# Deeper rings for the FFN hidden tiles, and the layer-1 softmax normalisation moved from GpSimd to the Vector engine

A Trainium2 kernel in raw Bass, reviewed for correctness before it was run.

## The reference

~~~python
import numpy as np
import jax
import jax.numpy as jnp
def _softmax(x, axis=-1):
    return jax.nn.softmax(x, axis=axis)
def _gelu(x):
    return jax.nn.gelu(x, approximate=True)
def _silu(x):
    return jax.nn.silu(x)
def _sigmoid(x):
    return jax.nn.sigmoid(x)
def _layernorm(x, axis=-1, eps=1e-05):
    m = jnp.mean(x, axis=axis, keepdims=True)
    v = jnp.var(x, axis=axis, keepdims=True)
    return (x - m) / jnp.sqrt(v + eps)
def _scatter_add(tgt, idx, src, axis=0):
    return tgt.at[idx].add(src)
def _segment_sum(src, seg, n):
    return jax.ops.segment_sum(src, seg, n)
kernel_name = 'mk_xattn_ffn_d2_seqx_r8_e19464'
def setup_inputs(seed: int=0):
    np.random.seed(seed)
    _w = jnp.asarray
    def _rec_inputs():
        import jax
        import jax.numpy as jnp
        _rk = jax.random.key(seed)
        x = 4.136e-05 + 0.9999 * jax.random.normal(jax.random.fold_in(_rk, 1), (2, 512, 128), jnp.float32)
        _lenS = 512 - jax.random.randint(jax.random.fold_in(_rk, 7), (2,), 0, max(1, 512 // 4) + 1, jnp.int32)
        _lenS2 = 32 - jax.random.randint(jax.random.fold_in(_rk, 8), (2,), 0, max(1, 32 // 4) + 1, jnp.int32)
        _ctx_1024P = jax.random.normal(jax.random.fold_in(_rk, 11), (2, 16, 128), jnp.float32)
        _ctx_1024c = jax.random.dirichlet(jax.random.fold_in(_rk, 511), 0.3 * jnp.ones((16,), jnp.float32), (2, 32))
        _ctx_1024t = jnp.einsum('bsk,bkd->bsd', _ctx_1024c, _ctx_1024P)
        _ctx_1024t = _ctx_1024t * jax.lax.rsqrt(jnp.mean(jnp.square(_ctx_1024t)) + 1e-12) * 0.953939
        ctx_1024 = 7.22013e-05 + 1.00017 * (_ctx_1024t + 0.3 * jax.random.normal(jax.random.fold_in(_rk, 611), (2, 32, 128), jnp.float32))
        _validS = jnp.arange(512)[None, :] < _lenS[:, None]
        _validS2 = jnp.arange(32)[None, :] < _lenS2[:, None]
        _causal = jnp.tril(jnp.ones((512, 512), dtype=bool))
        mask_BxS2_bk1 = jnp.broadcast_to(_validS2[:, :], (2, 32))
        mask_BxS2_bk0 = jnp.logical_not(jnp.broadcast_to(_validS2[:, :], (2, 32)))
        return (x, ctx_1024, mask_BxS2_bk1, mask_BxS2_bk0)
    x, ctx_1024, mask_BxS2_bk1, mask_BxS2_bk0 = _rec_inputs()
    def _L0_xattn_setup():
        import jax, jax.numpy as jnp
        import numpy as np
        B, S, T, D, H = (4, 256, 256, 128, 16)
        HD = D // H
        key = jax.random.key(seed)
        ks = jax.random.split(key, 7)
        src = jax.random.normal(ks[0], (B, S, D), dtype=jnp.float32)
        tgt = jax.random.normal(ks[1], (B, T, D), dtype=jnp.float32)
        attention_mask = jax.random.bernoulli(ks[2], 0.9, (B, S))
        scale = 1.0 / np.sqrt(D)
        Wq = jax.random.normal(ks[3], (D, D), dtype=jnp.float32) * scale
        Wk = jax.random.normal(ks[4], (D, D), dtype=jnp.float32) * scale
        Wv = jax.random.normal(ks[5], (D, D), dtype=jnp.float32) * scale
        Wo = jax.random.normal(ks[6], (D, D), dtype=jnp.float32) * scale
        return {'src': src, 'tgt': tgt, 'attention_mask': attention_mask, 'Wq': Wq, 'Wk': Wk, 'Wv': Wv, 'Wo': Wo}
    _L0_xattn_all = _L0_xattn_setup()
    _L0_xattn_in = {k: v for k, v in _L0_xattn_all.items() if k in ('Wq', 'Wk', 'Wv', 'Wo')}
    del _L0_xattn_all
    def _L0_ffn_setup():
        import jax, jax.numpy as jnp
        import numpy as np
        H = 128
        I = 256
        E = 8
        B, S = (2, 128)
        def _swiglu(x, wg, wu, wd):
            return jax.nn.silu(x @ wg) * (x @ wu) @ wd
        key = jax.random.key(seed)
        ks = jax.random.split(key, 8)
        sc_h = 1.0 / np.sqrt(H)
        sc_i = 1.0 / np.sqrt(I)
        return {'hidden_states': jax.random.normal(ks[0], (B, S, H), jnp.float32), 'gate_w': jax.random.normal(ks[1], (H, E), jnp.float32) * sc_h, 'sh_gate': jax.random.normal(ks[2], (H, I), jnp.float32) * sc_h, 'sh_up': jax.random.normal(ks[3], (H, I), jnp.float32) * sc_h, 'sh_down': jax.random.normal(ks[4], (I, H), jnp.float32) * sc_i, 'rt_gate': jax.random.normal(ks[5], (E, H, I), jnp.float32) * sc_h, 'rt_up': jax.random.normal(ks[6], (E, H, I), jnp.float32) * sc_h, 'rt_down': jax.random.normal(ks[7], (E, I, H), jnp.float32) * sc_i}
    _L0_ffn_all = _L0_ffn_setup()
    _L0_ffn_in = {k: v for k, v in _L0_ffn_all.items() if k in ('gate_w', 'sh_gate', 'sh_up', 'sh_down', 'rt_gate', 'rt_up', 'rt_down')}
    del _L0_ffn_all
    def _L1_xattn_setup():
        import jax, jax.numpy as jnp
        import numpy as np
        NUM_HEADS, NUM_KV, HEAD_DIM, WIDTH = (4, 1, 32, 128)
        MASK_FILL = -2.3819763e+38
        def _apply_rope(x, positions, max_wavelength=10000.0):
            d = x.shape[-1]
            freq_exp = 2.0 / d * jnp.arange(d // 2, dtype=jnp.float32)
            timescale = max_wavelength ** freq_exp
            radians = positions[..., None].astype(jnp.float32) / timescale
            radians = radians[..., None, :]
            sin, cos = (jnp.sin(radians), jnp.cos(radians))
            x1, x2 = jnp.split(x, 2, axis=-1)
            out = jnp.concatenate([x1 * cos - x2 * sin, x2 * cos + x1 * sin], axis=-1)
            return out.astype(x.dtype)
        def _rmsnorm(x, scale):
            var = jnp.mean(jnp.square(x.astype(jnp.float32)), axis=-1, keepdims=True)
            normed = x * jax.lax.rsqrt(var + 1e-06)
            return (normed * (1 + scale)).astype(x.dtype)
        key = jax.random.key(seed)
        ks = jax.random.split(key, 7)
        B, T, S = (8, 64, 256)
        return {'x': jax.random.normal(ks[0], (B, T, WIDTH), jnp.float32), 'mem_seq': jax.random.normal(ks[1], (B, S, WIDTH), jnp.float32), 'mem_mask': jax.random.randint(ks[2], (B, S), 0, 2).astype(bool), 'rms_scale': jax.random.normal(ks[3], (WIDTH,), jnp.float32) * 0.02, 'q_w': jax.random.normal(ks[4], (NUM_HEADS, WIDTH, HEAD_DIM), jnp.float32) / np.sqrt(WIDTH), 'kv_w': jax.random.normal(ks[5], (2, NUM_KV, WIDTH, HEAD_DIM), jnp.float32) / np.sqrt(WIDTH), 'out_w': jax.random.normal(ks[6], (NUM_HEADS, HEAD_DIM, WIDTH), jnp.float32) / np.sqrt(NUM_HEADS * HEAD_DIM)}
    _L1_xattn_all = _L1_xattn_setup()
    _L1_xattn_in = {k: v for k, v in _L1_xattn_all.items() if k in ('rms_scale', 'q_w', 'kv_w', 'out_w')}
    del _L1_xattn_all
    def _L1_ffn_setup():
        import jax, jax.numpy as jnp
        import numpy as np
        B, S, D, E, F, TOP_K = (4, 256, 128, 8, 512, 2)
        key = jax.random.key(seed)
        k0, k1, k2, k3 = jax.random.split(key, 4)
        init = lambda k, shape, fan: (jax.random.normal(k, shape, jnp.float32) / np.sqrt(fan)).astype(jnp.float32)
        return {'x': jax.random.normal(k0, (B, S, D), jnp.float32), 'gate_w': init(k1, (D, E), D), 'w1': init(k2, (E, D, F), D), 'b1': jnp.zeros((E, F), jnp.float32), 'w2': init(k3, (E, F, D), F), 'b2': jnp.zeros((E, D), jnp.float32)}
    _L1_ffn_all = _L1_ffn_setup()
    _L1_ffn_in = {k: v for k, v in _L1_ffn_all.items() if k in ('gate_w', 'w1', 'b1', 'w2', 'b2')}
    del _L1_ffn_all
    return {'x': x, 'ctx_1024': ctx_1024, 'mask_BxS2_bk1': mask_BxS2_bk1, 'mask_BxS2_bk0': mask_BxS2_bk0, 'L0_xattn_Wq': _L0_xattn_in['Wq'], 'L0_xattn_Wk': _L0_xattn_in['Wk'], 'L0_xattn_Wv': _L0_xattn_in['Wv'], 'L0_xattn_Wo': _L0_xattn_in['Wo'], 'L0_ffn_gate_w': _L0_ffn_in['gate_w'], 'L0_ffn_sh_gate': _L0_ffn_in['sh_gate'], 'L0_ffn_sh_up': _L0_ffn_in['sh_up'], 'L0_ffn_sh_down': _L0_ffn_in['sh_down'], 'L0_ffn_rt_gate': _L0_ffn_in['rt_gate'], 'L0_ffn_rt_up': _L0_ffn_in['rt_up'], 'L0_ffn_rt_down': _L0_ffn_in['rt_down'], 'L1_xattn_rms_scale': _L1_xattn_in['rms_scale'], 'L1_xattn_q_w': _L1_xattn_in['q_w'], 'L1_xattn_kv_w': _L1_xattn_in['kv_w'], 'L1_xattn_out_w': _L1_xattn_in['out_w'], 'L1_ffn_gate_w': _L1_ffn_in['gate_w'], 'L1_ffn_w1': _L1_ffn_in['w1'], 'L1_ffn_b1': _L1_ffn_in['b1'], 'L1_ffn_w2': _L1_ffn_in['w2'], 'L1_ffn_b2': _L1_ffn_in['b2']}
def reference(x, ctx_1024, mask_BxS2_bk1, mask_BxS2_bk0, L0_xattn_Wq, L0_xattn_Wk, L0_xattn_Wv, L0_xattn_Wo, L0_ffn_gate_w, L0_ffn_sh_gate, L0_ffn_sh_up, L0_ffn_sh_down, L0_ffn_rt_gate, L0_ffn_rt_up, L0_ffn_rt_down, L1_xattn_rms_scale, L1_xattn_q_w, L1_xattn_kv_w, L1_xattn_out_w, L1_ffn_gate_w, L1_ffn_w1, L1_ffn_b1, L1_ffn_w2, L1_ffn_b2):
    import jax
    import jax.numpy as jnp
    def _L0_xattn_ref(src, tgt, attention_mask, Wq, Wk, Wv, Wo):
        import jax, jax.numpy as jnp
        import numpy as np
        B, S, T, D, H = (4, 256, 256, 128, 16)
        HD = D // H
        b, s, d = src.shape
        t = tgt.shape[1]
        q = (tgt @ Wq.T).reshape(b, t, H, HD).transpose(0, 2, 1, 3)
        k = (src @ Wk.T).reshape(b, s, H, HD).transpose(0, 2, 1, 3)
        v = (src @ Wv.T).reshape(b, s, H, HD).transpose(0, 2, 1, 3)
        scores = jnp.einsum('bhtd,bhsd->bhts', q, k) / np.sqrt(HD)
        mask = attention_mask[:, None, None, :]
        scores = jnp.where(mask, scores, -jnp.inf)
        attn = jax.nn.softmax(scores, axis=-1)
        out = jnp.einsum('bhts,bhsd->bhtd', attn, v)
        out = out.transpose(0, 2, 1, 3).reshape(b, t, d)
        return out @ Wo.T
    def _L0_ffn_ref(hidden_states, gate_w, sh_gate, sh_up, sh_down, rt_gate, rt_up, rt_down):
        import jax, jax.numpy as jnp
        import numpy as np
        H = 128
        I = 256
        E = 8
        B, S = (2, 128)
        def _swiglu(x, wg, wu, wd):
            return jax.nn.silu(x @ wg) * (x @ wu) @ wd
        b, s, h = hidden_states.shape
        x = hidden_states.reshape(-1, h)
        logits = x @ gate_w
        top_val = jnp.max(logits, axis=-1, keepdims=True)
        top_id = jnp.argmax(logits, axis=-1)
        score = jax.nn.sigmoid(top_val)
        xs = x * score
        g = jnp.einsum('th,ehi->eti', xs, rt_gate)
        u = jnp.einsum('th,ehi->eti', xs, rt_up)
        act = jax.nn.silu(g) * u
        y = jnp.einsum('eti,eih->eth', act, rt_down)
        onehot = jax.nn.one_hot(top_id, E, dtype=x.dtype)
        routed = jnp.einsum('eth,te->th', y, onehot)
        shared = _swiglu(x, sh_gate, sh_up, sh_down)
        return (shared + routed).reshape(b, s, h)
    def _L1_xattn_ref(x, mem_seq, mem_mask, rms_scale, q_w, kv_w, out_w):
        import jax, jax.numpy as jnp
        import numpy as np
        NUM_HEADS, NUM_KV, HEAD_DIM, WIDTH = (4, 1, 32, 128)
        MASK_FILL = -2.3819763e+38
        def _apply_rope(x, positions, max_wavelength=10000.0):
            d = x.shape[-1]
            freq_exp = 2.0 / d * jnp.arange(d // 2, dtype=jnp.float32)
            timescale = max_wavelength ** freq_exp
            radians = positions[..., None].astype(jnp.float32) / timescale
            radians = radians[..., None, :]
            sin, cos = (jnp.sin(radians), jnp.cos(radians))
            x1, x2 = jnp.split(x, 2, axis=-1)
            out = jnp.concatenate([x1 * cos - x2 * sin, x2 * cos + x1 * sin], axis=-1)
            return out.astype(x.dtype)
        def _rmsnorm(x, scale):
            var = jnp.mean(jnp.square(x.astype(jnp.float32)), axis=-1, keepdims=True)
            normed = x * jax.lax.rsqrt(var + 1e-06)
            return (normed * (1 + scale)).astype(x.dtype)
        B, S, _ = mem_seq.shape
        T = x.shape[1]
        G = NUM_HEADS // NUM_KV
        xn = _rmsnorm(x, rms_scale)
        mn = _rmsnorm(mem_seq, rms_scale)
        q = jnp.einsum('BTD,NDH->BTNH', xn, q_w)
        kv = jnp.einsum('BSD,cKDH->cBSKH', mn, kv_w)
        k, v = (kv[0], kv[1])
        q_pos = jnp.broadcast_to(jnp.arange(S, T + S), (B, T))
        k_pos = jnp.broadcast_to(jnp.arange(S), (B, S))
        q = _apply_rope(q, q_pos) * HEAD_DIM ** (-0.5)
        k = _apply_rope(k, k_pos)
        q = q.reshape(B, T, NUM_KV, G, HEAD_DIM)
        logits = jnp.einsum('BTKGH,BSKH->BKGTS', q, k, preferred_element_type=jnp.float32)
        masked = jnp.where(mem_mask[:, None, None, None, :], logits, MASK_FILL)
        probs = jax.nn.softmax(masked, axis=-1).astype(x.dtype)
        enc = jnp.einsum('BKGTS,BSKH->BTKGH', probs, v).reshape(B, T, NUM_HEADS, HEAD_DIM)
        return jnp.einsum('BTNH,NHD->BTD', enc, out_w)
    def _L1_ffn_ref(x, gate_w, w1, b1, w2, b2):
        import jax, jax.numpy as jnp
        import numpy as np
        B, S, D, E, F, TOP_K = (4, 256, 128, 8, 512, 2)
        b, s, d = x.shape
        e = gate_w.shape[1]
        xf = x.reshape(-1, d)
        t = xf.shape[0]
        logits = xf @ gate_w
        top_w, top_idx = jax.lax.top_k(logits, TOP_K)
        top_w = jax.nn.softmax(top_w.astype(jnp.float32), axis=-1).astype(x.dtype)
        combine = jnp.zeros((t, e), x.dtype).at[jnp.arange(t)[:, None], top_idx].add(top_w)
        h = jax.nn.gelu(jnp.einsum('td,edf->tef', xf, w1) + b1, approximate=False)
        y = jnp.einsum('tef,efd->ted', h, w2) + b2
        out = jnp.einsum('ted,te->td', y, combine)
        return out.reshape(b, s, d)
    x = x + _L0_xattn_ref(ctx_1024, _layernorm(x, axis=-1), mask_BxS2_bk1, L0_xattn_Wq, L0_xattn_Wk, L0_xattn_Wv, L0_xattn_Wo)
    x = x + _L0_ffn_ref(_layernorm(x, axis=-1), L0_ffn_gate_w, L0_ffn_sh_gate, L0_ffn_sh_up, L0_ffn_sh_down, L0_ffn_rt_gate, L0_ffn_rt_up, L0_ffn_rt_down)
    x = x + _L1_xattn_ref(_layernorm(x, axis=-1), ctx_1024, mask_BxS2_bk0, L1_xattn_rms_scale, L1_xattn_q_w, L1_xattn_kv_w, L1_xattn_out_w)
    x = x + _L1_ffn_ref(_layernorm(x, axis=-1), L1_ffn_gate_w, L1_ffn_w1, L1_ffn_b1, L1_ffn_w2, L1_ffn_b2)
    return x
_drawn_inputs = setup_inputs
def setup_inputs(seed=0):
    import zlib
    import numpy as np
    out = dict(_drawn_inputs(seed))
    spreads = {'L1_ffn_b1': (0.0, 0.1), 'L1_ffn_b2': (0.0, 0.1)}
    factors = {}
    for name, (base, spread) in spreads.items():
        noise = np.random.default_rng([zlib.crc32(name.encode()), seed]).standard_normal(out[name].shape)
        drawn = base * np.exp(spread * noise) if base else spread * noise
        out[name] = jnp.asarray(drawn.astype(out[name].dtype))
    for name, factor in factors.items():
        out[name] = (out[name] * factor).astype(out[name].dtype)
    return out
~~~

## The kernel before

This version passed the check below.

Parts that the change does not touch are left out, as marked.

~~~python
from contextlib import ExitStack
import numpy as np
import concourse.bass as bass
from concourse import mybir
ALU = mybir.AluOpType
ACT = mybir.ActivationFunctionType
F32 = mybir.dt.float32
F32R = mybir.dt.float32r
BF16 = mybir.dt.bfloat16
U8 = mybir.dt.uint8
U32 = mybir.dt.uint32
AX_X = mybir.AxisListType.X
P = 128
B, S, D = 2, 512, 128
T = S // P
SC = 32
H0, H1 = 16, 4
HD0, HD1 = D // H0, D // H1
E = 8
I0 = 256
C0 = I0 // P
F1 = 512
C1 = F1 // P
U0 = E + 1
W0C = 2 * I0 + C0 * D
W1C = F1 + C1 * D
RAW = 3
LAG0, LAG1 = 3, 3
EARLY = 5
HB, HR = 3, 4
N0, N1 = U0 * C0, E * C1
LN_EPS, RMS_EPS = 1e-5, 1e-6
MASKED0, MASKED1 = 3.0e38, 2.3819763e38
ATT0 = dict(stats=0, normed=1, turned=3, sub01=4, sub23=6, exp=7, sums=8, pt01=10, pt23=11, add=13, normed2=14,
            turned2=16, route=17)
ATT0_PE = dict(normed=2, scores01=3, scores23=5, probs01=9, probs23=10, out=12, normed2=15, logits=16)
ATT1 = [dict(y=2, add_y=4, normed=5, turned=7, rotate=8, softmax=10, exp=10, sums=11, pt=13, add=14, normed2=15,
             turned2=17, route=18, ct=21, b2c=22),
        dict(y=3, add_y=6, normed=8, turned=11, rotate=13, softmax=16, exp=17, sums=18, pt=21, add=24, normed2=26,
             turned2=29, route=32, ct=35, b2c=37)]
ATT1_PE = [dict(y=3, normed=6, queries=7, scores=9, probs=12, out=13, normed2=16, logits=17, weights=20, bias=21),
           dict(y=5, normed=10, queries=12, scores=15, probs=20, out=23, normed2=28, logits=30, weights=34, bias=36)]
PA_ = dict(ctxT=0, wkT=64, wvT=192, bm0s=320, bm0=336, wq=352, ident=480, woT=608, _end=736)
PA_KEYS = PA_["wq"]
PB_ = dict(qw=0, kw=128, vw=160, ow=192, rms=320, gate0=321, gate1=329, b1=337, bm1=369, bm1s=373,
           cosk=377, sink=409, iota=441, _end=449)
def two_moe_layers(nc, x, pack_a, pack_b, selectors, b2_rows, rope_q, ctx, masks, w0, w1, out):
    with ExitStack() as stack:
        def sb(name, shape, dt=F32):
            return stack.enter_context(nc.sbuf_tensor(name, shape, dt))
        def sem(name):
            return stack.enter_context(nc.semaphore(name))
        bank = [stack.enter_context(nc.psum_tensor(f"bank{i}", [P, 512], F32)) for i in range(8)]
        def tiles(ap):
            return ap.rearrange("p (t d) -> p t d", t=T)
        X = sb("X", [P, B, T, D])
        pa = sb("pa", [P, PA_["_end"]])
        pb = sb("pb", [P, PB_["_end"]])
        b2 = sb("b2", [2 * E, D])
        rope = sb("rope", [P, 2, S])
        ctx_sb = sb("ctx_sb", [B * SC, D])
        mask_u8 = sb("mask_u8", [1, 2, B * SC], U8)
        maskb = sb("maskb", [1, 2, B * SC], BF16)
        ones1 = sb("ones1", [1, P], BF16)
        neg_half = sb("neg_half", [P, T])
        KVbd = sb("KVbd", [P, 2, B, H0, SC])
        Kbd, Vbd = KVbd[:, 0], KVbd[:, 1]
        M0 = sb("M0", [P, B, 512])
        VW0 = sb("VW0", [P, B, 4, D])
        zT = sb("zT", [P, S])
        Sc = sb("Sc", [P, T, H0, SC])
        PT = KVbd[:].rearrange("p k b h s -> p (k b h s)").rearrange("p (t c q) -> p t c q", t=T, c=4)
        mx0 = sb("mx0", [P, T, H0])
        sm0 = sb("sm0", [P, T, H0])
        rs0 = sb("rs0", [P, T, H0])
        csq = sb("csq", [B * SC, D])
        cms = sb("cms", [B * SC, 1])
        cve = sb("cve", [B * SC, 1])
        crs = sb("crs", [B * SC, 1])
        mn = sb("mn", [B * SC, D])
        mnT = sb("mnT", [P, B * SC])
        rms1 = sb("rms1", [P, 1])
        wq1 = sb("wq1", [P, H1, HD1])
        wq1s = sb("wq1s", [P, H1, HD1])
        wk1 = sb("wk1", [P, H1, HD1])
        wk1s = sb("wk1s", [P, H1, HD1])
        wv1 = sb("wv1", [P, H1, HD1])
        kr = sb("kr", [P, 3, B, SC])
        Kbd1 = sb("Kbd1", [P, B, H1, SC])
        Vbd1 = sb("Vbd1", [P, B, H1, SC])
        VW1 = sb("VW1", [P, B, D])
        qr = sb("qr", [P, 2, S])
        S1 = sb("S1", [P, T * H1, SC])
        P1T = sb("P1T", [P, T, P])
        mx1 = sb("mx1", [P, T * H1])
        sm1 = sb("sm1", [P, T * H1])
        rs1 = sb("rs1", [P, T * H1])
        st = sb("st", [P, T, 6])
        mv = sb("mv", [P, T, 2])
        ve = sb("ve", [P, T])
        rstd = sb("rstd", [P, T])
        ZA = sb("ZA", [P, T, D])
        ZF = sb("ZF", [P, B, T, D])
        gates = sb("gates", [P, 2, 2, E], F32R)
        zhi = sb("zhi", [P, B, S], F32R)
        zlo = sb("zlo", [P, B, S], F32R)
        lg = sb("lg", [P, T, E])
        top = sb("top", [P, T, 8])
        ix = sb("ix", [P, T, 8], U32)
        ixf = sb("ixf", [P, T, 2])
        th = sb("th", [P, T])
        df = sb("df", [P, T])
        sc = sb("sc", [P, T, 2])
        oh = sb("oh", [P, T, E])
        oh2 = sb("oh2", [P, T, E])
# ... lines 116 to 131 left out
        sg = sb("sg", [P, 2, S])
        h = sb("h", [P, HB, S])
        hhi = sb("hhi", [P, HR, S], F32R)
        hlo = sb("hlo", [P, HR, S], F32R)
        yT = sb("yT", [P, S])
        cbs = sg
# ... lines 138 to 145 left out
        def over_rows(ap, n):
            return ap.unsqueeze(1).to_broadcast([ap.shape[0], n, ap.shape[1]])
        def over_cols(ap, n):
            return ap.unsqueeze(2).to_broadcast([ap.shape[0], ap.shape[1], n])
        names = """keys_in pa_in pb_in sel_in b2_in rope_in ctx_in mask_in out_stored
# ... lines 151 to 155 left out
            zfT_psum zhi_set zlo_set gates_hi_set gates_set lg_psum lg_set top_set ix_set ixf_set oh_set th_set sc_set ohs_set
            yT_set yT_psum q_psum q_sin q_set l1_psum mx1_set s1_sub s1_exp sm1_set rs1_set p1_norm p1T_psum
            p1T_set o1_psum df_set sc1_set oh2_set ohw_set cmb_set c16hi_set c16_set cT_psum cT_set b2_psum b2c_set
            w0hi_set w1hi_set w_lo_set xm_set xmT_psum xmhi_set xmlo_set gu_psum silu_set h_set hhi_set hlo_set
# ... lines 160 to 165 left out
        X_ORDER = [("a", 0), ("a", 1), ("f", 0), ("b", 0), ("f", 1), ("b", 1), ("o", 0), ("o", 1)]
        LN_ORDER = [("a", 0), ("A", 0), ("a", 1), ("A", 1), ("b", 0), ("B", 0), ("b", 1), ("B", 1)]
# ... lines 168 to 181 left out
        def w1_free(e):
            units = min(U0, -(-(e + 1) * W1C // W0C))
            return N0 + units * C0
        W1_AT0 = {w1_free(e) - N0 + LAG0 + 1: e for e in range(E) if w1_free(e) - N0 + LAG0 + 1 < N0}
        W1_AT1 = {3 + 2 * k: e for k, e in enumerate(sorted(set(range(E)) - set(W1_AT0.values())))}
        def turns_masked(g, u, c):
            return u + 1 < U0 and c == 0
        def tick(*sides):
            for side in sides:
                next(side, None)
        x_d = x.rearrange("b (p t) d -> b p (t d)", t=T)
        out_d = out.rearrange("b (p t) d -> b p (t d)", t=T)
        block = stack.enter_context(nc.Block())
        @block.sync
        def _(sp):
            sp.dma_start(X[:, 0].rearrange("p t d -> p (t d)"), x_d[0]).then_inc(x_in[0], 16)
            sp.dma_start(pa[:, PA_KEYS:], pack_a[:, PA_KEYS:]).then_inc(s["pa_in"], 16)
            sp.wait_ge(s["pa_in"], 16)
            for w in range(U0 + E):
                if w == 2:
                    sp.dma_start(X[:, 1].rearrange("p t d -> p (t d)"), x_d[1]).then_inc(x_in[1], 16)
                if w >= RAW:
                    sp.wait_ge(s["w_lo_set"], w - RAW + 1)
                if w < U0:
                    sp.dma_start(raw[:, w % RAW, 0:W0C], w0[w]).then_inc(w_in[w % RAW], 16)
                else:
                    sp.dma_start(raw[:, w % RAW, :], w1[w - U0]).then_inc(w_in[w % RAW], 16)
            for g in range(B):
                parts = 1 if g == 0 else 2
                for k in range(parts):
                    n = T // parts
                    sp.wait_ge(s["x_updated"], x_count("o", g) - T + (k + 1) * n)
                    sp.dma_start(out_d[g][:, k * n * D:(k + 1) * n * D],
                                 X[:, g, k * n:(k + 1) * n].rearrange("p t d -> p (t d)")).then_inc(s["out_stored"], 16)
            sp.wait_ge(s["out_stored"], 16 * 3)
        @block.gpsimd
        def _(pool):
            nc.gpsimd.memset(neg_half[:], -0.5)
            nc.gpsimd.memset(ones1[:], 1.0).then_inc(s["const_set"], 1)
            pool.wait_ge(s["const_set"], 1)
            def power(stage, g):
                pool.wait_ge(s["ve_set"], ln_count(stage, g))
                nc.gpsimd.tensor_tensor(rstd[:], ve[:], neg_half[:], ALU.pow).then_inc(s["rstd_set"], 1)
            def context_power():
                pool.wait_ge(s["cve_set"], 1)
                nc.gpsimd.tensor_tensor(crs[:], cve[:], neg_half[0:B * SC, 0:1], ALU.pow).then_inc(s["crs_set"], 1)
            def weights_low(w):
                r = w % RAW
                if w < U0:
                    hi, lo, c = w0hi[:, w], w0lo[:, w], W0C
                    pool.wait_ge(s["w0hi_set"], w + 1)
                else:
                    hi, lo, c = w1hi[:, w - U0], w1lo[:, w - U0], W1C
                    pool.wait_ge(s["w1hi_set"], w - U0 + 1)
                pool.wait_ge(w_in[r], 16 * (w // RAW + 1))
                nc.gpsimd.tensor_tensor(lo, raw[:, r, 0:c], hi.bitcast(F32), ALU.subtract).then_inc(s["w_lo_set"], 1)
            def normalise0(g, t):
                pool.wait_ge(s["rs0_set"], g * T + t + 1)
                nc.gpsimd.tensor_tensor(Sc[:, t], Sc[:, t],
                                        over_cols(rs0[:, t], SC), ALU.mult).then_inc(p_norm[t], 1)
            def attention0(g):
                at = ATT0
                for k in range(max(at.values()) + 1):
                    if k == at["stats"]:
                        power("a", g)
                    if k == at["sums"]:
                        if g == 0:
                            weights_low(0)
                            weights_low(1)
                        for t in range(T if g else T - 1):
                            normalise0(g, t)
                        if g == 0:
                            context_power()
                            weights_low(2)
                    if k == at["add"]:
                        power("A", g)
                    yield
            def attention1(g):
                at = ATT1[g]
                for k in range(max(at.values()) + 1):
                    if k == at["add_y"]:
                        power("b", g)
                    if k == at["rotate"]:
                        pool.wait_ge(s["q_sin"], g + 1)
                        nc.gpsimd.tensor_tensor(qr[:, 0], qr[:, 0], qr[:, 1], ALU.add).then_inc(s["q_set"], 1)
                    if k == at["sums"]:
                        pool.wait_ge(s["rs1_set"], g + 1)
                        nc.gpsimd.tensor_tensor(S1[:], S1[:], over_cols(rs1[:], SC), ALU.mult).then_inc(s["p1_norm"], 1)
                    if k == at["add"]:
                        power("B", g)
                    yield
            def mask_x(n):
                g, e = divmod(n, E)
                if n == 0:
                    pool.wait_ge(s["sel_set"], 1)
                pool.wait_ge(s["ohs_set"], g + 1)
                if n >= 2:
                    pool.wait_ge(s["xmT_psum"], n - 1)
                nc.gpsimd.tensor_tensor(xm[:, n % 2], ZF[:, g], over_cols(ohs[:, g, :, e], D),
                                        ALU.mult).then_inc(s["xm_set"], 1)
            def add_y(n):
                g, e = divmod(n, E)
                pool.wait_ge(s["ym_set"], n + 1)
                if e == 0:
                    pool.wait_ge(s["b2c_set"], g + 1)
                    if g:
                        pool.wait_ge(s["accT_psum"], g)
                else:
                    pool.wait_ge(s["acc_set"], n)
                nc.gpsimd.tensor_tensor(acc[:], ym[:, n % 2], b2c[:] if e == 0 else acc[:],
                                        ALU.add).then_inc(s["acc_set"], 1)
            for _ in attention0(0):
                pass
            for w in range(3, EARLY):
                weights_low(w)
            mask_x(0)
            beside = [attention0(1), attention1(0), attention1(1)]
            for g in range(B):
                for u in range(U0):
                    for c in range(C0):
                        tick(beside[g])
                        n = g * E + u + 1
                        if c == 0 and u < E and n < B * E:
                            mask_x(n)
                        if c == 1 and g == 0 and u + EARLY < U0:
                            weights_low(u + EARLY)
                        if g == 1 and u * C0 + c in W1_AT0:
                            weights_low(U0 + W1_AT0[u * C0 + c])
            for g in range(B):
                for e in range(E):
                    for c in range(C1):
                        tick(*beside[1 + g:])
                        if c == C1 - 1 and g * E + e >= 1:
                            add_y(g * E + e - 1)
                        if g == 0 and e * C1 + c in W1_AT1:
                            weights_low(U0 + W1_AT1[e * C1 + c])
        @block.scalar
        def _(act):
            act.dma_start(pa[:, 0:PA_KEYS], pack_a[:, 0:PA_KEYS]).then_inc(s["keys_in"], 16)
            act.dma_start(mask_u8[:].rearrange("p a b -> p (a b)"), masks).then_inc(s["mask_in"], 16)
            act.dma_start(pb[:], pack_b).then_inc(s["pb_in"], 16)
            act.dma_start(ctx_sb[:], ctx).then_inc(s["ctx_in"], 16)
            act.dma_start(sel, selectors).then_inc(s["sel_in"], 16)
            act.dma_start(b2[:], b2_rows).then_inc(s["b2_in"], 16)
            act.dma_start(rope[:], rope_q).then_inc(s["rope_in"], 16)
            def copy(out_, in_):
                return nc.scalar.activation(out_, in_, ACT.Copy)
            def attention0(g):
                at = ATT0
                for k in range(max(at.values()) + 1):
                    if k == at["turned"]:
                        act.wait_ge(s["zaT_psum"], g + 1)
                        if g:
                            act.wait_ge(s["s_psum"], T * g)
                        copy(zT[:], bank[6][:]).then_inc(s["zaT_set"], 1)
                        if g == 0:
                            weights0_high(0)
                            weights0_high(1)
                    if k == at["exp"]:
                        for t in range(T):
                            if g == 0 and t == T - 1:
                                setup_products()
                                weights0_high(2)
                            act.wait_ge(s["s_sub"], g * T + t + 1)
                            nc.scalar.activation(Sc[:, t], Sc[:, t], ACT.Exp).then_inc(s["s_exp"], 1)
                        if g:
                            nc.scalar.preload_act_table(ACT.Silu)
                    for kk, t0 in ((at["pt01"], 0), (at["pt23"], 2)):
                        if k == kk:
                            for t in (t0, t0 + 1):
                                act.wait_ge(s["pT_psum"], g * T + t + 1)
                                if g and t == 0:
                                    act.wait_ge(s["o_psum"], g * T)
# ... lines 355 to 372 left out
            def attention1(g):
                at = ATT1[g]
                for k in range(max(at.values()) + 1):
# ... lines 376 to 387 left out
                    if k == at["exp"]:
                        act.wait_ge(s["s1_sub"], g + 1)
                        nc.scalar.activation(S1[:], S1[:], ACT.Exp).then_inc(s["s1_exp"], 1)
                        nc.scalar.preload_act_table(ACT.Gelu if g else ACT.Silu)
                    if k == at["pt"]:
# ... lines 393 to 417 left out
            def hidden_high(i):
                act.wait_ge(s["h_set"], i + 1)
                if i >= HR:
                    act.wait_ge(s["down0_done"], i - HR + 1)
                copy(hhi[:, i % HR], h[:, i % HB]).then_inc(s["hhi_set"], 1)
            def weights1_high(e):
                w = U0 + e
# ... lines 425 to 471 left out
            for g in range(B):
                for e in range(E):
                    for c in range(C1):
                        j = g * N1 + e * C1 + c
                        tick(*beside[1 + g:])
                        act.wait_ge(s["up_psum"], j + 1)
                        if j >= HB:
                            act.wait_ge(s["lo1_set"], j - HB + 1)
                        else:
                            act.wait_ge(s["hlo_set"], B * N0 - HB + j + 1)
                        bias = pb[:, PB_["b1"] + e * C1 + c:PB_["b1"] + e * C1 + c + 1]
                        nc.scalar.activation(h[:, j % HB], bank[j % 3][:], ACT.Gelu, bias=bias).then_inc(s["gelu_set"], 1)
                        if j % 2:
                            if j >= HR:
                                act.wait_ge(s["down1_done"], j - HR + 1)
                            else:
                                act.wait_ge(s["down0_done"], B * N0 - HR + j + 1)
                            nc.scalar.activation(hhi[:, j % HR], bank[j % 3][:], ACT.Gelu,
                                                 bias=bias).then_inc(s["gelu_hi_set"], 1)
                        if c == 0 and g * E + e:
# ... lines 492 to 496 left out
        def _(dve):
# ... lines 498 to 531 left out
            def blocks_of_keys(b):
                v.tensor_tensor(Kbd[:, b], over_rows(bank[7][:, b * SC:(b + 1) * SC], H0),
                                over_cols(a_("bm0s", H0), SC), ALU.mult).then_inc(s["kbd0_set"], 1)
            def setup0_rest():
                blocks_of_keys(1)
                for b in range(B):
                    last = v.tensor_tensor(Vbd[:, b], over_rows(bank[7][:, (B + b) * SC:(B + b + 1) * SC], H0),
                                           over_cols(a_("bm0", H0), SC), ALU.mult)
                last.then_inc(s["vbd0_set"], 1)
            def setup1_weights():
# ... lines 542 to 566 left out
            def setup1_keys():
# ... lines 568 to 573 left out
                for b in range(B):
                    v.tensor_tensor(Vbd1[:, b], over_rows(kv[:, 2, b], H1), over_cols(b_("bm1", H1), SC), ALU.mult)
                dve.wait_ge(s["kr_set"], 1)
                for b in range(B):
                    last = v.tensor_tensor(Kbd1[:, b], over_rows(kr[:, 2, b], H1), over_cols(b_("bm1s", H1), SC),
                                           ALU.mult)
                last.then_inc(s["kvbd1_set"], 1)
# ... lines 581 to 586 left out
            def route(layer, g):
# ... lines 588 to 602 left out
                dve.wait_ge(s["ixf_set"], n)
                v.tensor_tensor(oh[:], over_rows(b_("iota", E), T), over_cols(ixf[:, :, 0], E),
                                ALU.is_equal).then_inc(s["oh_set"], 1)
            def less_maximum0(g, t):
# ... lines 607 to 611 left out
                if g:
                    dve.wait_ge(s["pT_psum"], (g - 1) * T + t + 1)
                v.tensor_tensor(Sc[:, t], scores, over_cols(mx0[:, t], SC), ALU.subtract).then_inc(s["s_sub"], 1)
            def sums0(g, t):
                n = g * T + t
# ... lines 617 to 622 left out
            def attention0(g):
                at = ATT0
                for k in range(max(at.values()) + 1):
                    if k == at["stats"]:
                        dve.wait_ge(x_in[g], 16)
                        statistics("a", g)
                        if g == 0:
                            setup0()
                    if k == at["normed"]:
                        if g:
                            dve.wait_ge(s["zaT_psum"], g)
                        normalise("a", g, ZA)
                        if g == 0:
                            setup0_rest()
                    if k == at["sub01"]:
                        less_maximum0(g, 0)
                        less_maximum0(g, 1)
                    if k == at["sub23"]:
                        less_maximum0(g, 2)
                        if g == 0:
                            sums0(g, 0)
                            sums0(g, 1)
                        less_maximum0(g, 3)
                    if k == at["sums"]:
                        for t in range(0 if g else 2, T):
                            sums0(g, t)
                        if g == 0:
                            dve.wait_ge(s["rs0_set"], T)
                            v.tensor_tensor(Sc[:, T - 1], Sc[:, T - 1], over_cols(rs0[:, T - 1], SC),
                                            ALU.mult).then_inc(p_norm[T - 1], 1)
                            setup1_weights()
                    if k == at["add"]:
                        if g == 0:
                            dve.wait_ge(s["crs_set"], 1)
                            v.tensor_scalar(mn[:], ctx_sb[:], crs[:], None, ALU.mult).then_inc(s["mn_set"], 1)
                            statistics("A", g, added=True)
                        else:
                            dve.wait_ge(s["o_psum"], (g + 1) * T)
                            add_x(g, bank[6][:])
                            dve.wait_ge(s["x_updated"], x_count("a", g))
                            statistics("A", g)
                    if k == at["normed2"]:
                        normalise("A", g, ZF[:, g])
                        if g == 0:
                            setup1_keys()
                    if k == at["turned2"]:
                        split_rows(0, g)
                    if k == at["route"]:
                        route(0, g)
                        dve.wait_ge(s["th_set"], r_count(0, g))
                        v.tensor_scalar(sc[:, :, 0], th[:], 0.5, 0.5, ALU.mult, ALU.add).then_inc(s["sc_set"], 1)
                        dve.wait_ge(s["sc_set"], g + 1)
                        dve.wait_ge(s["oh_set"], r_count(0, g))
                        v.tensor_tensor(ohs[:, g], oh[:], over_cols(sc[:, :, 0], E), ALU.mult).then_inc(s["ohs_set"], 1)
                    yield
            def attention1(g):
                at = ATT1[g]
                for k in range(max(at.values()) + 1):
                    if k == at["add_y"]:
                        dve.wait_ge(s["yT_psum"], g + 1)
                        add_x(g, bank[6][:])
                        dve.wait_ge(s["x_updated"], x_count("f", g))
                        statistics("b", g)
                    if k == at["normed"]:
                        dve.wait_ge(s["zaT_psum"], B + g)
                        normalise("b", g, ZA)
                    if k == at["rotate"]:
                        dve.wait_ge(s["q_psum"], 2 * g + 1)
                        dve.wait_ge(s["rope_in"], 16)
                        if g:
                            dve.wait_ge(s["l1_psum"], g)
                        v.tensor_tensor(qr[:, 0], bank[6][:], rope[:, 0], ALU.mult)
                        dve.wait_ge(s["q_psum"], 2 * g + 2)
                        v.tensor_tensor(qr[:, 1], bank[7][:], rope[:, 1], ALU.mult).then_inc(s["q_sin"], 1)
                    if k == at["softmax"]:
                        dve.wait_ge(s["l1_psum"], g + 1)
                        logits = bank[6][:].rearrange("p (n s) -> p n s", s=SC)
                        v.reduce_max(mx1[:], logits, AX_X).then_inc(s["mx1_set"], 1)
                        dve.wait_ge(s["mx1_set"], g + 1)
                        if g:
                            dve.wait_ge(s["p1T_psum"], g)
                        v.tensor_tensor(S1[:], logits, over_cols(mx1[:], SC), ALU.subtract).then_inc(s["s1_sub"], 1)
                    if k == at["sums"]:
                        dve.wait_ge(s["s1_exp"], g + 1)
                        v.reduce_sum(sm1[:], S1[:], AX_X).then_inc(s["sm1_set"], 1)
                        dve.wait_ge(s["sm1_set"], g + 1)
                        v.reciprocal(rs1[:], sm1[:]).then_inc(s["rs1_set"], 1)
                    if k == at["add"]:
                        dve.wait_ge(s["o1_psum"], g + 1)
                        add_x(g, bank[6][:])
                        dve.wait_ge(s["x_updated"], x_count("b", g))
                        statistics("B", g)
                    if k == at["normed2"]:
                        dve.wait_ge(s["xm_set"], (g + 1) * E)
                        normalise("B", g, ZF[:, g])
                    if k == at["turned2"]:
                        dve.wait_ge(s["gu_psum"], 2 * (g * N0 + C0))
                        split_rows(1, g)
                    if k == at["route"]:
                        route(1, g)
                        v.tensor_tensor(oh2[:], over_rows(b_("iota", E), T), over_cols(ixf[:, :, 1], E),
                                        ALU.is_equal).then_inc(s["oh2_set"], 1)
                        dve.wait_ge(s["th_set"], r_count(1, g))
                        v.tensor_scalar(sc[:, :, 0], th[:], 0.5, 0.5, ALU.mult, ALU.add)
                        v.tensor_scalar(sc[:, :, 1], th[:], -0.5, 0.5, ALU.mult, ALU.add).then_inc(s["sc1_set"], 1)
                        dve.wait_ge(s["sc1_set"], g + 1)
                        dve.wait_ge(s["oh2_set"], g + 1)
                        v.tensor_tensor(oh[:], oh[:], over_cols(sc[:, :, 0], E), ALU.mult)
                        v.tensor_tensor(oh2[:], oh2[:], over_cols(sc[:, :, 1], E), ALU.mult).then_inc(s["ohw_set"], 1)
                        dve.wait_ge(s["ohw_set"], g + 1)
                        v.tensor_tensor(cmb[:], oh[:], oh2[:], ALU.add).then_inc(s["cmb_set"], 1)
                        dve.wait_ge(s["cmb_set"], g + 1)
                        if g:
                            dve.wait_ge(s["cT_psum"], g)
                        v.tensor_copy(c16[:, :, 0:E], cmb[:]).then_inc(s["c16hi_set"], 1)
                        dve.wait_ge(s["c16hi_set"], g + 1)
                        v.tensor_tensor(c16[:, :, E:2 * E], cmb[:], c16[:, :, 0:E].bitcast(F32),
                                        ALU.subtract).then_inc(s["c16_set"], 1)
                    yield
            def last_add():
                for t in range(T):
                    dve.wait_ge(s["last_psum"], t + 1)
                    v.tensor_tensor(X[:, 1, t], X[:, 1, t], last_bank(t)[:, 0:D],
                                    ALU.add).then_inc(s["x_updated"], 1)
            def masked_low(n):
                dve.wait_ge(s["xmhi_set"], n + 1)
                if n >= 2:
                    dve.wait_ge(s["gu_psum"], gu_after(n - 2))
                v.tensor_tensor(xmlo[:, n % 2], bank[5][:], xmhi[:, n % 2].bitcast(F32),
                                ALU.subtract).then_inc(s["xmlo_set"], 1)
            def hidden_low(i):
                dve.wait_ge(s["hhi_set"], i + 1)
                if i >= HR:
                    dve.wait_ge(s["down0_done"], i - HR + 1)
                v.tensor_tensor(hlo[:, i % HR], h[:, i % HB], hhi[:, i % HR].bitcast(F32),
                                ALU.subtract).then_inc(s["hlo_set"], 1)
            for _ in attention0(0):
                pass
            dve.wait_ge(s["b2hi_set"], 1)
            v.tensor_tensor(b2lo[:], b2[:], b2hi[:].bitcast(F32),
                            ALU.subtract).then_inc(s["b2lo_set"], 1)
            beside = [attention0(1), attention1(0), attention1(1)]
            for g in range(B):
                for u in range(U0):
                    for c in range(C0):
                        i = g * N0 + u * C0 + c
                        tick(beside[g])
                        dve.wait_ge(s["silu_set"], i + 1)
                        dve.wait_ge(s["gu_psum"], 2 * i + 2)
                        if i >= HB:
                            dve.wait_ge(s["hhi_set"], i - HB + 1)
                            dve.wait_ge(s["hlo_set"], i - HB + 1)
                        v.tensor_tensor(h[:, i % HB], sg[:, i % 2], bank[2 * (i % 2) + 1][:],
                                        ALU.mult).then_inc(s["h_set"], 1)
                        if turns_masked(g, u, c):
                            masked_low(g * E + u)
                        if i:
                            hidden_low(i - 1)
            hidden_low(B * N0 - 1)
            def weigh_y(n):
                dve.wait_ge(s["down1_done"], C1 * (n + 1))
                dve.wait_ge(s["cbs_set"], n + 1)
                if n >= 2:
                    dve.wait_ge(s["acc_set"], n - 1)
                v.tensor_tensor(ym[:, n % 2], bank[3 + n % 2][:], cbs[:, n % 2], ALU.mult).then_inc(s["ym_set"], 1)
            for g in range(B):
                for e in range(E):
                    for c in range(C1):
                        j = g * N1 + e * C1 + c
                        tick(*beside[1 + g:])
                        dve.wait_ge(s["gelu_set"], j + 1)
                        if j >= HR:
                            dve.wait_ge(s["down1_done"], j - HR + 1)
                        else:
                            dve.wait_ge(s["down0_done"], B * N0 - HR + j + 1)
                        if j % 2:
                            dve.wait_ge(s["gelu_hi_set"], j // 2 + 1)
                        else:
                            v.tensor_copy(hhi[:, j % HR], h[:, j % HB]).then_inc(s["hi1_set"], 1)
                            dve.wait_ge(s["hi1_set"], j // 2 + 1)
                        v.tensor_tensor(hlo[:, j % HR], h[:, j % HB], hhi[:, j % HR].bitcast(F32),
                                        ALU.subtract).then_inc(s["lo1_set"], 1)
                        if c == LAG1 and g * E + e:
# ... lines 806 to 812 left out
        def _(pe):
# ... lines 814 to 944 left out
            def attention1(g):
                at = ATT1_PE[g]
                for k in range(max(at.values()) + 1):
# ... lines 948 to 974 left out
                    if k == at["probs"]:
                        pe.wait_ge(s["p1_norm"], g + 1)
                        for t in range(T):
                            last = tr(bank[7][:, t * P:(t + 1) * P],
                                      S1[:, t * H1:(t + 1) * H1].rearrange("p h s -> p (h s)"), ident)
                        last.then_inc(s["p1T_psum"], 1)
                    if k == at["out"]:
# ... lines 982 to 1035 left out
            def down0(i):
# ... lines 1037 to 1041 left out
                o = 2 * I0 + c * D
                product(bank[4][:], w0hi[:, u, o:o + D], w0lo[:, u, o:o + D], hhi[:, i % HR], hlo[:, i % HR],
                        r == 0, r == N0 - 1).then_inc(s["down0_done"], 1)
            def down1(j):
# ... lines 1046 to 1053 left out
                e = n % E
                product(bank[3 + n % 2][:], w1hi[:, e, o:o + D], w1lo[:, e, o:o + D], hhi[:, j % HR], hlo[:, j % HR],
                        c == 0, c == C1 - 1).then_inc(s["down1_done"], 1)
            pe.wait_ge(s["const_set"], 1)
# ... lines 1058 to 1119 left out
def kernel(**inputs):
# ... lines 1121 to 1147 left out
    pack_b = cols([qw, kvw[0], kvw[1], a["L1_xattn_out_w"].reshape(H1 * HD1, D), a["L1_xattn_rms_scale"][:, None],
                   a["L0_ffn_gate_w"], a["L1_ffn_gate_w"], a["L1_ffn_b1"].reshape(E, C1, P).transpose(2, 0, 1), bm1,
                   bm1 * f32(HD1 ** -0.5), cosk, sink, np.tile(np.arange(E, dtype=f32), (P, 1))], PB_)
# ... lines 1151 to 1163 left out
    for name, v in dict(x=a["x"], pack_a=pack_a, pack_b=pack_b, selectors=selectors, b2_rows=b2_rows, rope_q=rope_q, ctx=ctx, masks=masks,
# ... lines 1165 to 1167 left out
        args.append(nc.dram_tensor(f"in_{name}", v.shape, mybir.dt.from_np(v.dtype), kind="ExternalInput").ap())
    out = nc.dram_tensor("out_0", (B, S, D), F32, kind="ExternalOutput").ap()
# ... lines 1170 to 1173 left out
~~~

## The change

The change gives the FFN pipelines more slack. `h` becomes a ring of four tiles, and its split halves `hhi` and `hlo` become rings of five, so ScalarE and VectorE can run further ahead of the down products. It also moves the in-place multiply of `S1` by `rs1` from GpSimd to VectorE, directly after the reciprocal. That removes a cross-engine hop from the layer-1 attention chain and frees GpSimd for weight splitting, masking and accumulation.

~~~diff
--- before.py
+++ after.py
@@ -26,9 +26,9 @@
 W1C = F1 + C1 * D
 RAW = 3
 LAG0, LAG1 = 3, 3
 EARLY = 5
-HB, HR = 3, 4
+HB, HR = 4, 5
 N0, N1 = U0 * C0, E * C1
 LN_EPS, RMS_EPS = 1e-5, 1e-6
 MASKED0, MASKED1 = 3.0e38, 2.3819763e38
 ATT0 = dict(stats=0, normed=1, turned=3, sub01=4, sub23=6, exp=7, sums=8, pt01=10, pt23=11, add=13, normed2=14,
@@ -263,11 +263,8 @@
                         power("b", g)
                     if k == at["rotate"]:
                         pool.wait_ge(s["q_sin"], g + 1)
                         nc.gpsimd.tensor_tensor(qr[:, 0], qr[:, 0], qr[:, 1], ALU.add).then_inc(s["q_set"], 1)
-                    if k == at["sums"]:
-                        pool.wait_ge(s["rs1_set"], g + 1)
-                        nc.gpsimd.tensor_tensor(S1[:], S1[:], over_cols(rs1[:], SC), ALU.mult).then_inc(s["p1_norm"], 1)
                     if k == at["add"]:
                         power("B", g)
                     yield
             def mask_x(n):
@@ -706,8 +703,10 @@
                         dve.wait_ge(s["s1_exp"], g + 1)
                         v.reduce_sum(sm1[:], S1[:], AX_X).then_inc(s["sm1_set"], 1)
                         dve.wait_ge(s["sm1_set"], g + 1)
                         v.reciprocal(rs1[:], sm1[:]).then_inc(s["rs1_set"], 1)
+                        dve.wait_ge(s["rs1_set"], g + 1)
+                        v.tensor_tensor(S1[:], S1[:], over_cols(rs1[:], SC), ALU.mult).then_inc(s["p1_norm"], 1)
                     if k == at["add"]:
                         dve.wait_ge(s["o1_psum"], g + 1)
                         add_x(g, bank[6][:])
                         dve.wait_ge(s["x_updated"], x_count("b", g))
~~~

## The check

The check is the build for the chip, then a run in the instruction-level simulator with its race detector on. The run must end, and the outputs must be finite and agree with the reference within bounds. The ways it can end:

A. it passes
B. a data race: two accesses to the same memory (SBUF, PSUM or DRAM) that nothing orders, a PSUM bank conflict among them
C. a semaphore race: a wait that different increments can meet, or an increment or clear that is not ordered with a wait and can change what the wait sees
D. deadlock or hang: instructions wait on each other for ever, whether the build finds the cycle, the simulator stops, or the run times out
E. NaN or inf turns up in an output or on the way
F. wrong values: finite, but they differ from the reference by more than the check allows
G. a read of memory that was never written or still holds another tile's data, or an access out of bounds
H. the build refuses the kernel: no space, an operand or instruction that the hardware rules do not allow, or a check of the builder such as low-precision accumulation
I. the chip stops the program with an error

## The review, before the run

**S1 on VectorE.** `reduce_sum` reads `S1`, and `sm1_set` is waited on before the reciprocal. The new `dve.wait_ge(s["rs1_set"], g + 1)` orders the write of `rs1` before the multiply. `p1_norm` still rises once per `g`, and PE still waits `p1_norm >= g + 1` before its transposes. The next batch's subtract into `S1` waits `p1T_psum >= g`. `S1` is [128, 16, 32] and `over_cols(rs1[:], SC)` matches it. The GpSimd generator keeps its tick count, because that comes from `max(at.values())`. Its remaining steps have their own waits (`q_sin`, `ve_set`). No cycle appears. Safe.

**h ring, HB = 4.** In layer 0 the write at `i` waits `hhi_set` and `hlo_set >= i - 3`. At the handover the wait is `hlo_set >= B * N0 - HB + j + 1`. With `B * N0 = 36` and 36 % 4 = 0, tile 32 + j held slot j, so the wait names the right tile. In layer 1, `lo1_set >= j - 3` is correct. Safe.

**hhi/hlo ring, HR = 5, inside one layer.** Tiles `i` and `i - 5` share a slot, and `down0_done >= i - 4` or `down1_done >= j - 4` covers the PE reader. In layer 1 a slot now alternates between a ScalarE writer (odd j) and a VectorE writer (even j). The `down1_done` wait orders both behind the previous VectorE read, because the down product needs `lo1_set`. Safe.

**hhi/hlo ring at the layer change.** Both engines wait `down0_done >= B * N0 - HR + j + 1`. That formula assumes tile 36 - HR + j sits in slot j, which needs 36 to be a multiple of HR. It held for 4. For 5, 36 % 5 = 1:

- slot 0 was last used by tile 35, slot 1 by 31, slot 2 by 32, slot 3 by 33, slot 4 by 34;
- j = 1, 2, 3, 4 wait for 33, 34, 35, 36 and need 32, 33, 34, 35, which is enough;
- j = 0 waits for 32 (tile 31) and needs 36 (tile 35).

So `v.tensor_copy(hhi[:, j % HR], h[:, j % HB])` at j = 0, and the `hlo` subtract after it, write slot 0. `down0(35)` reads `hhi[:, 35 % 5]` and `hlo[:, 35 % 5]`, which is the same slot.

Something else could still order them: `gelu_set >= 1` implies `up_psum >= 1`, which would be enough if PE issued `down0(35)` before the first layer-1 up product. The PE loop is not shown. With `LAG0 = 3`, though, down products trail by three steps, and the lag appears to cross the layer change:

- `W1_AT1` starts at step 3;
- `ATT1[1]` has `y=3`;
- the handover waits on `down0_done` would otherwise be redundant.

This puts tiles 33, 34 and 35 at layer-1 steps 0, 1 and 2, after up product 0. VectorE's step 0 also runs `route(1, 0)`, but nothing shown there depends on tile 35's down product. VectorE's own `hidden_low(35)` comes earlier in program order, which does not protect PE's read.

The likely result is an unordered VectorE write against a PE read. It could also corrupt the last contribution to batch 1's layer-0 FFN, but the race detector should speak first.

**SBUF space.** The rings grow by 2048 bytes for `h` and 2048 each for `hhi` and `hlo`, 6144 bytes per partition. The Trainium skill's SBUF page gives about 208 KiB usable. The visible tensors, plus guesses for the omitted ones (shared weight buffers near 64 KiB, `raw` 12 KiB, mask and accumulation tiles), come to roughly 198–204 KiB before the change. It may fit, but a build refusal is a real second risk.

**Numerics, layouts, dtypes.** The arithmetic is the same, with the multiply on another engine. All operands remain fp32 SBUF tiles starting at partition 0. PSUM bank use is unchanged. No new uninitialised reads.

Least trust: the j = 0 handover of slot 0 in `hhi` and `hlo`.

Chances: A 8%, B 71%, C 1%, D 2%, E 1%, F 3%, G 1%, H 12%, I 1%.

Forecast: B

## The result

The version failed with a data race.

~~~text
RaceCondition: Single-core race (core 0)
WRITE(hhi) without proper synchronization with prior op READ(hhi) which is PE instruction #565, but this WRITE is only synchronized with PE instructions through #550.
Prior Instruction I-2942 :  PE Matmult out=[dt.float32@bank4_set:[[512, 128], [1, 512]]] in=[dt.float32r@hhi_set:[[2560, 128], [1, 512]], dt.float32r@wlo_set+6784:[[8192, 128], [1, 128]]] start_tensor_calc=False stop_tensor_calc=True tile_size=(128, 128) tile_position=(0, 0)  update:S[down0_done]++1
Current Instruction I-1677 : DVE TensorCopy wait:S[down0_done]>=32 out=[dt.float32r@hhi_set:[[2560, 128], [1, 512]]] in=[dt.float32@h_set:[[2048, 128], [1, 512]]]  update:S[hi1_set]++1
~~~

## The repair

A later version passed the same check. Against the failing version:

~~~diff
--- before.py
+++ after.py
@@ -21,19 +21,19 @@
 C0 = I0 // P
 F1 = 512
 C1 = F1 // P
 U0 = E + 1
 W0C = 2 * I0 + C0 * D
 W1C = F1 + C1 * D
 RAW = 3
 LAG0, LAG1 = 3, 3
 EARLY = 5
-HB, HR = 4, 5
+HB, HR = 4, 4
 N0, N1 = U0 * C0, E * C1
 LN_EPS, RMS_EPS = 1e-5, 1e-6
 MASKED0, MASKED1 = 3.0e38, 2.3819763e38
 ATT0 = dict(stats=0, normed=1, turned=3, sub01=4, sub23=6, exp=7, sums=8, pt01=10, pt23=11, add=13, normed2=14,
             turned2=16, route=17)
 ATT0_PE = dict(normed=2, scores01=3, scores23=5, probs01=9, probs23=10, out=12, normed2=15, logits=16)
 ATT1 = [dict(y=2, add_y=4, normed=5, turned=7, rotate=8, softmax=10, exp=10, sums=11, pt=13, add=14, normed2=15,
              turned2=17, route=18, ct=21, b2c=22),
         dict(y=3, add_y=6, normed=8, turned=11, rotate=13, softmax=16, exp=17, sums=18, pt=21, add=24, normed2=26,
~~~

## Why

The fault is `HR = 5` combined with the layer handover, whose wait keeps the form `dve.wait_ge(s["down0_done"], B * N0 - HR + j + 1)`.

**What the wait assumes.** Layer 0 puts tile `i` in slot `i % HR`, with `i` running from 0 to 35, since `B * N0` is 2 × 18 = 36. Layer 1 restarts the ring with `j % HR`. The wait covers tile 36 - HR + j, so it names the last tile of slot j only if 36 is a multiple of `HR`. That held for 4. For 5, 36 % 5 = 1 and every slot is off by one:

| j | slot | wait value | last layer-0 tile in slot | value needed |
|---|---|---|---|---|
| 0 | 0 | 32 | 35 | 36 |
| 1 | 1 | 33 | 31 | 32 |
| 2 | 2 | 34 | 32 | 33 |
| 3 | 3 | 35 | 33 | 34 |
| 4 | 4 | 36 | 34 | 35 |

Only j = 0 is too weak. The others wait one product longer than they need.

**The message matches j = 0.**
- The writer is the `TensorCopy` with `wait:S[down0_done]>=32` and `update:S[hi1_set]++1`, which is `v.tensor_copy(hhi[:, j % HR], h[:, j % HB])`. The wait value 32 occurs only at j = 0.
- Its `hhi` access shows no offset, so it is slot 0. The row length 2560 is 5 × 512.
- The reader updates `down0_done`, also reads `hhi` without an offset, and reads `wlo_set+6784`. With `W0C = 768`, 6784 = 8 × 768 + 512 + 128, which is u = 8, c = 1, if `w0lo` starts at the base of `wlo`.
- That tile is i = 17 or i = 35. Since 17 % 5 = 2 and 35 % 5 = 0, it is tile 35.

The message also settles the order on PE. VectorE has already waited on `gelu_set`, which ScalarE raises only after `up_psum` reached 1. So PE work through the first layer-1 up product is ordered before the copy. The detector still knows PE only through #550, and the reader is #565. The last layer-0 down product is therefore issued after that up product.

Nothing else orders the two. VectorE's earlier `hidden_low(B * N0 - 1)` finishes VectorE's own read of tile 35, not PE's. The `hlo` subtract at j = 0 writes slot 0 of `hlo` under the same wait, while `down0` for tile 35 reads `hlo[:, i % HR]`. The report names only the `hhi` pair.

**The repair.** It changes one number: `HB, HR = 4, 4`. Since 36 % 4 = 0, the handover waits become 33, 34, 35 and 36 for j = 0 to 3. The tiles last in those slots are 32, 33, 34 and 35, so each wait is exactly the one needed. The later waits, `down1_done >= j - HR + 1`, follow the same constant. The writes to both `hhi` and `hlo` are now ordered behind the PE reads, so this is a cure and does not merely silence the check.

The deeper `h` ring and the move of the `S1` multiply to VectorE stay in the passing version, so neither causes the race. `HB = 4` is harmless because 36 % 4 = 0; the old value 3 also divides 36.

**Not run:** keeping five slots by indexing layer 1 with `(B * N0 + j) % HR` at every use of `hhi` and `hlo`. Then the existing wait formula would name the right tile. The evidence does not show whether five slots would be faster.

## On a chip

The fault is real on a chip: nothing orders VectorE's overwrite of slot 0 behind PE's last layer-0 read, and the Trainium skill's architecture overview says engines run independently and that unsynchronised access to the same memory is a real hazard. If the write came first, the last down product would use layer-1 hidden values and batch 1's layer-0 FFN output would be wrong, with no error expected. Whether the timing would lose the race on hardware is not shown.

## The review in hindsight

The review named the cause, the writing line and the reading tile, and forecast the right letter. The deciding step was "That formula assumes tile 36 - HR + j sits in slot j, which needs 36 to be a multiple of HR", followed by listing all five slots. That list showed only j = 0 to be too weak, and the reported wait value 32 is the one at j = 0.

It also looked for another ordering path through `gelu_set` and `up_psum`. It judged from `LAG0` and the schedule that PE's last down products come after the first layer-1 up product. The PE loop is left out, so this had to stay an inference; the gap between #550 and #565 bears it out.

The 12% on a build refusal rested on guessed sizes for omitted tensors. The build accepted the larger rings. The clearance of the `S1` move and of `HB = 4` held up, since both are in the version that passed.

## What to carry to other kernels

When a ring's depth changes, check every place where one loop hands the ring to another and the second restarts its index at zero. A wait such as `total - depth + j + 1` names the last tile of slot j only if the depth divides the total; otherwise list, for each slot, the last tile that used it and the count needed. Weak and over-strict waits can appear together, so check every j below the depth. Finishing the writer's own reads does not protect another engine's read of the same slot.
